# A change to a kernel

A Trainium2 kernel in Tile for eight cores. Each change is traced through the code before it is run; then its result is given, and at the end why.

## The inputs

From the reference program:

~~~python
kernel_name = 'mk_conv_seq_d1_conv_nchw256_124839'
_drawn_inputs = setup_float32
def setup_float32(seed: int = 0):
    np.random.seed(seed)
    _w = jnp.asarray
    def _rec_inputs():
        import jax
        import jax.numpy as jnp
        _gk = jax.random.key(0)
        x = 7.22e-05 + 1 * jax.random.normal(jax.random.fold_in(_gk, 1), (32, 256, 32, 32), jnp.float32)
        return x
    x = _rec_inputs()
    def _L0_conv_setup():
        import jax, jax.numpy as jnp
        import numpy as np
        EPS = 1e-05
        GROUPS = 8
        def group_norm(x, w, b):
            B, C, H, W = x.shape
            xg = x.reshape(B, GROUPS, C // GROUPS, H, W)
            mu = xg.mean(axis=(2, 3, 4), keepdims=True)
            var = xg.var(axis=(2, 3, 4), keepdims=True)
            xn = ((xg - mu) * jax.lax.rsqrt(var + EPS)).reshape(B, C, H, W)
            return xn * w[None, :, None, None] + b[None, :, None, None]
        key = jax.random.key(0)
        ks = jax.random.split(key, 6)
        B, C, H, W = (32, 256, 32, 32)
        x = jax.random.normal(ks[0], (B, C, H, W), dtype=jnp.float32)
        norm_w = jnp.ones((C,), dtype=jnp.float32)
        norm_b = jnp.zeros((C,), dtype=jnp.float32)
        qkv_w = jax.random.normal(ks[1], (3 * C, C), dtype=jnp.float32) * C ** (-0.5)
        proj_w = jax.random.normal(ks[2], (C, C), dtype=jnp.float32) * C ** (-0.5)
        proj_b = jnp.zeros((C,), dtype=jnp.float32)
        return {'x': x, 'norm_w': norm_w, 'norm_b': norm_b, 'qkv_w': qkv_w, 'proj_w': proj_w, 'proj_b': proj_b}
    _L0_conv_all = _L0_conv_setup()
    _L0_conv_in = {k: v for k, v in _L0_conv_all.items() if k in ('norm_w', 'norm_b', 'qkv_w', 'proj_w', 'proj_b', )}
    del _L0_conv_all
    return {
        "x": x,
        "L0_conv_norm_w": _L0_conv_in["norm_w"],
        "L0_conv_norm_b": _L0_conv_in["norm_b"],
        "L0_conv_qkv_w": _L0_conv_in["qkv_w"],
        "L0_conv_proj_w": _L0_conv_in["proj_w"],
        "L0_conv_proj_b": _L0_conv_in["proj_b"],
    }
def setup_float32(seed=0):
    import zlib
    import numpy as np
    out = dict(_drawn_inputs(seed))
    spreads = {'L0_conv_norm_w': (1.0, 0.2), 'L0_conv_norm_b': (0.0, 0.1), 'L0_conv_proj_b': (0.0, 0.1)}
    factors = {}
    for name, (base, spread) in spreads.items():
        noise = np.random.default_rng([zlib.crc32(name.encode()), seed]).standard_normal(out[name].shape)
        drawn = base * np.exp(spread * noise) if base else spread * noise
        out[name] = jnp.asarray(drawn.astype(out[name].dtype))
    for name, factor in factors.items():
        out[name] = (out[name] * factor).astype(out[name].dtype)
    return out
def setup_inputs():
    return {k: jnp.asarray(v).astype(jnp.bfloat16) for k, v in setup_float32(0).items()}
~~~

## The kernel

This version passes the check below.

~~~python
import concourse.bass as bass
import concourse.tile as tile
from concourse import mybir
from concourse.kernels.custom_comms.operand import get_peer_info
from concourse.kernels.custom_comms.mesh import tile_mesh_allgather_device
from concourse.libnrt import ArmIdentity
BF16 = mybir.dt.bfloat16
F32 = mybir.dt.float32
I32 = mybir.dt.int32
ALU = mybir.AluOpType
ACT = mybir.ActivationFunctionType
ENG = mybir.EngineType
AX = mybir.AxisListType
NCORES = 8
C = 256
N = 1024
NIMG = 4
NH = 2
HN = N // NH
CT = 2
MT = N // 128
NS = MT // 2
EPS = 1e-5
SPLIT = (4, 5, 6, 7, 8, 9)
Z_HI = 2.0 ** 60
Z_LO = 2.0 ** -60
def input_shard_spec():
    return {"x": (("core_a", "core_b", "hbm"), None, None, None)}
def _phys_of_logical():
    return {ArmIdentity(k, n=128).logical: ArmIdentity(k, n=128).pa for k in range(128)}
def kernel(tc, ins, outs):
    nc = tc.nc
    x, out = ins["x"], outs[0]
    xv = x.rearrange("b (t p) h w -> b p t (h w)", p=128)
    xd = x.rearrange("b (t p) h w -> b t p (h w)", p=128)
    ov = out.rearrange("b (t p) h w -> b p t (h w)", p=128)
    orv = out.rearrange("(r i) (t p) h w -> i t p r (h w)", p=128, i=NIMG)
    phys = _phys_of_logical()
    blocks = [(i, h, 0, HN) for i in range(NIMG - 1) for h in range(NH)]
    blocks += [(NIMG - 1, h, q0, HN // 2) for h in range(NH) for q0 in (0, HN // 2)]
    NB = len(blocks)
    chunks = [(b, 0, CT) for b in range(NB) if b not in SPLIT]
    chunks += [(b, c2, 1) for b in SPLIT for c2 in range(CT)]
    chunks.sort()
    chunk_of = {(b, c0 + cn - 1): k for k, (b, c0, cn) in enumerate(chunks)}
    with (
        tc.sbuf_pool(name="const", bufs=1) as const,
        tc.sbuf_pool(name="xs", bufs=NIMG) as xs,
        tc.sbuf_pool(name="work", bufs=2) as work,
        tc.sbuf_pool(name="small", bufs=2) as small,
        tc.psum_pool(name="ps_s", bufs=2) as ps_s,
        tc.psum_pool(name="ps_o", bufs=2) as ps_o,
        tc.psum_pool(name="ps_g", bufs=2) as ps_g,
    ):
        recv = const.tile([128, NCORES - 1, NIMG, NH, CT, HN], BF16, name="recv")
        every = const.tile([128, NCORES, 1], F32, name="every")
        bad = const.tile([128, 1], F32, name="bad")
        with (
            tc.collective(
                replica_groups=[list(range(NCORES))], shared_outs=[recv[:], every[:]],
                sems=len(chunks) + 2
            ) as cc,
            tc.manual_schedule(engines={ENG.PE, ENG.DVE, ENG.Activation, ENG.SP, ENG.Pool}),
        ):
            xt = [xs.tile([128, NH, CT, HN], BF16, name="xt") for _ in range(NIMG)]
            wqkv = const.tile([128, 6, C], BF16, name="wqkv")
            wqkv_v = ins["L0_conv_qkv_w"].rearrange("(t p) c -> p t c", p=128)
            wp = const.tile([128, CT, C], BF16, name="wp")
            vecs = const.tile([128, 3, CT], BF16, name="vecs")
            def load_x(eng, i, h):
                eng.dma_start(out=xt[i][:, h], in_=xv[i][:, :, h * HN:(h + 1) * HN])
            nc.scalar.preload_act_table_set("natural_log_exp_and_others")
            for h in range(NH):
                for ct in range(CT):
                    nc.sync.dma_start(out=xt[0][:, h, ct], in_=xv[0][:, ct, h * HN:(h + 1) * HN])
            nc.sync.dma_start(out=wqkv[:, 0:4, :], in_=wqkv_v[:, 0:4, :])
            for k, nm in enumerate(("L0_conv_norm_w", "L0_conv_norm_b", "L0_conv_proj_b")):
                nc.sync.dma_start(
                    out=vecs[:, k, :], in_=ins[nm].rearrange("(t p) -> p t", p=128))
            nc.sync.dma_start(
                out=wp[:], in_=ins["L0_conv_proj_w"].rearrange("(t p) c -> p t c", p=128))
            nc.sync.dma_start(out=wqkv[:, 4:6, :], in_=wqkv_v[:, 4:6, :])
            for i in range(1, NIMG):
                for h in range(NH):
                    load_x(nc.sync, i, h)
            ones = const.tile([128, 512], BF16, name="ones")
            nc.vector.memset(ones[:], 1.0)
            ident = const.tile([128, 128], BF16, name="ident")
            nc.gpsimd.memset(ident[:], 0.0)
            nc.gpsimd.affine_select(
                out=ident[:], in_=ident[:], compare_op=ALU.not_equal, fill=1.0, base=0,
                pattern=[[-1, 128]], channel_multiplier=1)
            gmat = const.tile([128, 128], F32, name="gmat")
            nc.vector.memset(gmat[:], 0.0)
            for g in range(4):
                nc.vector.memset(gmat[32 * g:32 * g + 32, 32 * g:32 * g + 32], 1.0 / 64.0)
            mhalf = const.tile([128, CT], F32, name="mhalf")
            nc.vector.memset(mhalf[:], -0.5)
            zlim = const.tile([128, 2], F32, name="zlim")
            nc.gpsimd.memset(zlim[:, 0:1], -Z_HI)
            nc.gpsimd.memset(zlim[:, 1:2], Z_LO)
            eps = const.tile([128, 1], F32, name="eps")
            nc.gpsimd.memset(eps[:], EPS)
            vecf = const.tile([128, 3, CT], F32, name="vecf")
            def warm(k):
                ps = ps_s.tile([128, 2, HN], F32, name="s")
                for _ in range(k):
                    nc.tensor.matmul(ps[:, 0, :], ones[:, :128], ones[:], start=True, stop=True)
            hs, gs, vs, norms = {}, {}, {}, {}
            def norm_stats(i, h, cts=range(CT)):
                if i not in norms:
                    norms[i] = {"st": small.tile([128, NH, CT, 6], F32, name="st"),
                                "mv": small.tile([128, NH, CT, 2], F32, name="mv")}
                for ct in cts:
                    nc.vector.bn_stats(norms[i]["st"][:, h, ct, :], xt[i][:, h, ct, :])
            def norm_stats_act(i, h, ct):
                mv = norms[i]["mv"]
                junk = small.tile([128, HN], BF16, name="junk")
                nc.scalar.activation(junk[:], xt[i][:, h, ct, :], ACT.Square, scale=HN ** -0.5,
                                     accum_out=mv[:, h, ct, 1:2])
                nc.scalar.activation(junk[:], xt[i][:, h, ct, :], ACT.Identity, scale=1.0 / HN,
                                     accum_out=mv[:, h, ct, 0:1])
            def norm_aggr(h, ct):
                nc.vector.bn_aggr(norms[0]["mv"][:, h, ct], norms[0]["st"][:, h, ct])
            def norm_second(h, ct):
                mv = norms[0]["mv"][:, h, ct]
                nc.vector.scalar_tensor_tensor(mv[:, 1:2], mv[:, 0:1], mv[:, 0:1], mv[:, 1:2],
                                               ALU.mult, ALU.add)
            def norm_pre(i, eng):
                st = norms[i]["st"][:].rearrange("p h t s -> p (h t) s")
                mv = norms[i]["mv"][:].rearrange("p h t s -> p (h t) s")
                for k in range(NH * CT):
                    nc.vector.bn_aggr(mv[:, k, :], st[:, k])
                sq = small.tile([128, NH * CT], F32, name="sq")
                eng.tensor_tensor(sq[:], mv[:, :, 0], mv[:, :, 0], ALU.mult)
                eng.tensor_tensor(mv[:, :, 1], mv[:, :, 1], sq[:], ALU.add)
                mv = norms[i]["mv"]
                eng.tensor_tensor(mv[:, 0], mv[:, 0], mv[:, 1], ALU.add)
            def norm_mm(i, halves=1):
                ps = ps_g.tile([128, CT, 2], F32, name="ps")
                for h in range(halves):
                    nc.tensor.matmul(ps[:].rearrange("p t s -> p (t s)"), gmat[:],
                                     norms[i]["mv"][:, h].rearrange("p t s -> p (t s)"),
                                     start=h == 0, stop=h == halves - 1)
                norms[i]["ps"] = ps
            def norm_post(i, eng):
                gm = small.tile([128, CT, 2], F32, name="gm")
                nc.scalar.copy(gm[:], norms[i]["ps"][:])
                var = small.tile([128, CT], F32, name="var")
                eng.tensor_tensor(var[:], gm[:, :, 0], gm[:, :, 0], ALU.mult)
                eng.tensor_tensor(var[:], gm[:, :, 1], var[:], ALU.subtract)
                eng.tensor_scalar(var[:], var[:], 0.0, EPS, ALU.max, ALU.add)
                rstd = small.tile([128, CT], F32, name="rstd")
                nc.gpsimd.tensor_tensor(rstd[:], var[:], mhalf[:], ALU.pow)
                ab = small.tile([128, 2, CT], F32, name="ab")
                eng.tensor_tensor(ab[:, 0], rstd[:], vecf[:, 0], ALU.mult)
                eng.tensor_tensor(ab[:, 1], gm[:, :, 0], ab[:, 0], ALU.mult)
                eng.tensor_tensor(ab[:, 1], vecf[:, 1], ab[:, 1], ALU.subtract)
                norms[i]["ab"] = ab
                hs[i] = work.tile([128, CT, N], BF16, name="h_sb")
            def norm_post_first():
                gp = norms[0]["ps"]
                var = small.tile([128, CT], F32, name="var")
                sq = small.tile([128, CT], F32, name="sqm")
                nc.scalar.activation(sq[:], gp[:, :, 0], ACT.Square)
                nc.vector.tensor_tensor(var[:], gp[:, :, 1], sq[:], ALU.subtract)
                nc.vector.tensor_scalar(var[:], var[:], 0.0, None, ALU.max)
                lnv = small.tile([128, CT], F32, name="lnv")
                nc.scalar.activation(lnv[:], var[:], ACT.Ln, bias=eps[:])
                rstd = small.tile([128, CT], F32, name="rstd")
                nc.scalar.activation(rstd[:], lnv[:], ACT.Exp, scale=-0.5)
                mw = small.tile([128, CT], F32, name="mw")
                nc.vector.scalar_tensor_tensor(mw[:], gp[:, :, 0], -1.0, vecf[:, 0], ALU.mult,
                                               ALU.mult)
                nc.vector.tensor_copy(msb[:].rearrange("p t c -> p (t c)"), mps[:])
                ab = small.tile([128, 2, CT], F32, name="ab")
                nc.vector.tensor_tensor(ab[:, 0], rstd[:], vecf[:, 0], ALU.mult)
                for ct in range(CT):
                    nc.vector.scalar_tensor_tensor(
                        ab[:, 1, ct:ct + 1], mw[:, ct:ct + 1], rstd[:, ct:ct + 1],
                        vecf[:, 1, ct:ct + 1], ALU.mult, ALU.add)
                norms[0]["ab"] = ab
                hs[0] = work.tile([128, CT, N], BF16, name="h_sb")
            def norm_apply(i, ct, halves, on_act=False):
                ab = norms[i]["ab"]
                h0, h1 = halves
                o = hs[i][:, ct, h0 * HN:h1 * HN].rearrange("p (h n) -> p h n", h=h1 - h0)
                if on_act:
                    nc.scalar.activation(o, xt[i][:, h0:h1, ct, :], ACT.Identity,
                                         scale=ab[:, 0, ct:ct + 1], bias=ab[:, 1, ct:ct + 1])
                else:
                    nc.vector.tensor_scalar(o, xt[i][:, h0:h1, ct, :], ab[:, 0, ct:ct + 1],
                                            ab[:, 1, ct:ct + 1], ALU.mult, ALU.add)
            def gproj(i, k, evac, spare=False):
                if k == 0:
                    gs[i] = work.tile([128, CT, N], BF16, name="g_sb")
                h, c2 = divmod(k, CT)
                ps = (ps_o.tile([128, 512], F32, name="po") if spare else
                      ps_g.tile([128, 512], F32, name="ps"))
                for ct in range(CT):
                    nc.tensor.matmul(ps[:], msb[:, ct, c2 * 128:(c2 + 1) * 128],
                                     hs[i][:, ct, h * HN:(h + 1) * HN],
                                     start=ct == 0, stop=ct == 1)
                evac(gs[i][:, c2, h * HN:(h + 1) * HN], ps[:])
            def vproj(i, k, evac):
                if k == 0:
                    vs[i] = work.tile([128, MT, C], BF16, name="v_sb")
                ps = ps_g.tile([128, 512], F32, name="ps")
                for q in range(2):
                    mt = 2 * k + q
                    for ct in range(CT):
                        nc.tensor.matmul(ps[:, q * C:(q + 1) * C],
                                         hs[i][:, ct, mt * 128:(mt + 1) * 128],
                                         wvp[:, ct, :], start=ct == 0, stop=ct == 1)
                evac(vs[i][:, 2 * k:2 * k + 2, :].rearrange("p m c -> p (m c)"), ps[:])
            pts, pss, rzs, pzs, pos = {}, {}, {}, {}, {}
            def cols(b):
                i, h, q0, w = blocks[b]
                return i, h, slice(q0, q0 + w), w, 1024 // w
            def wide(dt, k, w, size, name):
                t = work.tile([128, size], dt, name=name)
                return t[:, :k * w].rearrange("p (k w) -> p k w", w=w)
            def scores(b, j):
                i, h, qs, w, kt = cols(b)
                if j == 0:
                    pts[b] = wide(BF16, MT, w, MT * HN, "pt")
                pt = pts[b]
                ps = ps_s.tile([128, kt, w], F32, name="s")
                for k in range(kt):
                    mt = kt * j + k
                    for ct in range(CT):
                        nc.tensor.matmul(ps[:, k, :], hs[i][:, ct, mt * 128:(mt + 1) * 128],
                                         gs[i][:, ct, h * HN + qs.start:h * HN + qs.stop],
                                         start=ct == 0, stop=ct == 1)
                nc.scalar.activation(pt[:, kt * j:kt * (j + 1), :], ps[:], ACT.Exp,
                                     scale=C ** -0.5)
            def tree(b, kt):
                while kt > 1:
                    kt //= 2
                    w = cols(b)[3]
                    s1 = wide(BF16, kt, w, HN, "s1")
                    nc.vector.tensor_tensor(s1[:], pss[b][:, 0:kt], pss[b][:, kt:2 * kt], ALU.add)
                    pss[b] = s1
            def keysum(b, j):
                w, kt = cols(b)[3:]
                pt = pts[b]
                if j == 1:
                    pss[b] = wide(BF16, kt, w, N, "sm")
                    nc.vector.tensor_tensor(pss[b][:], pt[:, 0:kt], pt[:, kt:2 * kt], ALU.add)
                elif j > 1:
                    nc.vector.tensor_tensor(pss[b][:], pss[b][:], pt[:, kt * j:kt * (j + 1)],
                                            ALU.add)
                if kt * (j + 1) == MT:
                    tree(b, kt)
            zbad = const.tile([128, NB, 2], F32, name="zbad")
            def zcheck(b):
                pz = pzs[b]
                for k in range(2):
                    junk = small.tile([128, HN], BF16, name="zjunk")
                    nc.scalar.activation(junk[:, :pz.shape[-1]], pz[:], ACT.Relu,
                                         scale=1.0 - 2.0 * k, bias=zlim[:, k:k + 1],
                                         accum_out=zbad[:, b, k:k + 1])
            def zsum(b, more=(), check=True):
                w = cols(b)[3]
                pz = ps_g.tile([128, w], F32, name="ps")
                parts = [pss[b][:, 0], *more]
                for k, part in enumerate(parts):
                    nc.tensor.matmul(pz[:], ones[:, :128], part, start=k == 0,
                                     stop=k == len(parts) - 1)
                lz = wide(F32, 1, w, HN, "lz")[:, 0]
                nc.scalar.activation(lz, pz[:], ACT.Ln)
                rz = wide(F32, 1, w, HN, "rz")[:, 0]
                nc.scalar.activation(rz, lz, ACT.Exp, scale=-1.0)
                rzs[b] = rz
                pzs[b] = pz
                if check:
                    zcheck(b)
            def pv(b, c2, m0, m1):
                i, h, qs, w, kt = cols(b)
                if m0 == 0:
                    pos[b, c2] = ps_o.tile([128, w], F32, name="po")
                for mt in range(m0, m1):
                    nc.tensor.matmul(pos[b, c2][:], vs[i][:, mt, c2 * 128:(c2 + 1) * 128],
                                     pts[b][:, mt, :], start=mt == 0, stop=mt == MT - 1)
            def finish(b, c2, eng=nc.vector):
                i, h, qs, w, kt = cols(b)
                t = wide(F32, 1, w, HN, "t")[:, 0]
                nc.vector.tensor_tensor(t, pos[b, c2][:], rzs[b], ALU.mult)
                o = xt[i][:, h, c2, qs]
                if b < NB - 2:
                    eng.scalar_tensor_tensor(o, t, vecf[:, 2, c2:c2 + 1], o, ALU.add, ALU.add)
                else:
                    eng.tensor_tensor(o, t, xpb[:, c2, qs], ALU.add)
                if (b, c2) in chunk_of:
                    send(chunk_of[b, c2])
            sent = cc.sems[len(chunks) + 1]
            def sends_done():
                for arm in tc.SwitchCoreId([ENG.Pool], n=128):
                    rank = arm.logical % NCORES
                    if rank != 0:
                        p = get_peer_info(arm.pa, phys[arm.logical - rank])
                        cc.wait_inc(sent, len(chunks) * bin(p.peer_dma_mask).count("1"),
                                    acquire_for_writing=[t[:] for t in xt], block_collective=True)
            def send(k):
                b, c0, cn = chunks[k]
                i, h, qs, w, kt = cols(b)
                cs = slice(c0, c0 + cn)
                for arm in tc.SwitchCoreId([ENG.Pool, ENG.SP], n=128):
                    rank = arm.logical % NCORES
                    dst = phys[arm.logical - rank]
                    if rank != 0:
                        p = get_peer_info(arm.pa, dst)
                        cc.remote_dma(
                            recv[:, rank - 1, i, h, cs, qs], xt[i][:, h, cs, qs], remote_sem=cc.sems[k],
                            local_sem=sent, pid=p.peer_pid, routing_id=p.peer_routing_id,
                            dma_engine_mask=p.peer_dma_mask)
                    else:
                        inc = sum(
                            bin(get_peer_info(phys[arm.logical + r], dst).peer_dma_mask).count("1")
                            for r in range(1, NCORES))
                        if k == 0:
                            cc.wait_entry_barrier(synchronizes=[])
                        ohs = slice(h * HN + qs.start, h * HN + qs.stop)
                        if b < NB - 2:
                            nc.sync.dma_start(out=ov[i][:, cs, ohs], in_=xt[i][:, h, cs, qs])
                        cc.wait_inc(cc.sems[k], inc, acquire=[recv[:, :, i, h, cs, qs]])
                        for c2 in range(c0, c0 + cn):
                            nc.sync.dma_start(out=orv[i, c2][:, 1:, ohs],
                                              in_=recv[:, :, i, h, c2, qs])
            act_evac = nc.scalar.copy
            dve_evac = nc.vector.tensor_copy
            warm(9)
            norm_stats(0, 0, (0,))
            norm_stats_act(0, 0, 1)
            norm_aggr(0, 0)
            norm_stats(0, 1, (0,))
            norm_second(0, 0)
            norm_stats(0, 1, (1,))
            norm_aggr(1, 0)
            norm_aggr(1, 1)
            norm_second(1, 0)
            norm_second(1, 1)
            norm_mm(0, NH)
            msb = const.tile([128, CT, C], BF16, name="msb")
            mps = ps_o.tile([128, 512], F32, name="po")
            for ct in range(CT):
                for ot in range(CT):
                    nc.tensor.matmul(mps[:, ct * C:(ct + 1) * C],
                                     wqkv[:, ot, ct * 128:(ct + 1) * 128],
                                     wqkv[:, 2 + ot, :], start=ot == 0, stop=ot == 1)
            nc.vector.tensor_copy(vecf[:], vecs[:])
            norm_post_first()
            wpt = const.tile([128, CT, C], BF16, name="wpt")
            pt_ = ps_g.tile([128, 1024], BF16, name="ps")
            for ot in range(CT):
                for c2 in range(CT):
                    nc.tensor.transpose(pt_[:, (2 * ot + c2) * 128:(2 * ot + c2 + 1) * 128],
                                        wp[:, c2, ot * 128:(ot + 1) * 128], ident[:])
            nc.scalar.copy(wpt[:].rearrange("p t c -> p (t c)"), pt_[:, :512])
            warm(5)
            norm_apply(0, 0, (0, 1))
            norm_apply(0, 1, (0, 1))
            norm_apply(0, 0, (1, 2), on_act=True)
            norm_apply(0, 1, (1, 2))
            for k in range(2):
                gproj(0, k, act_evac if k % 2 else dve_evac)
            wvp = const.tile([128, CT, C], BF16, name="wvp")
            ps = ps_o.tile([128, 512], F32, name="po")
            for ct in range(CT):
                for ot in range(CT):
                    nc.tensor.matmul(ps[:, ct * C:(ct + 1) * C],
                                     wqkv[:, 4 + ot, ct * 128:(ct + 1) * 128],
                                     wpt[:, ot, :], start=ot == 0, stop=ot == 1)
            nc.scalar.copy(wvp[:].rearrange("p t c -> p (t c)"), ps[:])
            for k in range(2, 4):
                gproj(0, k, act_evac if k % 2 else dve_evac, spare=k > 2)
            xpb = const.tile([128, CT, HN], F32, name="xpb")
            for c2 in range(CT):
                nc.gpsimd.tensor_scalar(xpb[:, c2], xt[NIMG - 1][:, NH - 1, c2],
                                        vecf[:, 2, c2:c2 + 1], None, ALU.add)
            for b in range(NB - 1):
                i, h, qs, w, kt = cols(b)
                ns = MT // kt
                nxt = i + 1
                first = h == 0 and qs.start == 0
                for j in range(ns):
                    scores(b, j)
                    if first and nxt < NIMG and j == (2 if b == 0 else 0):
                        norm_mm(nxt)
                        norm_post(nxt, nc.gpsimd)
                    s0, s1 = 4 * j // ns, 4 * (j + 1) // ns
                    for s in range(s0, s1):
                        if first:
                            vproj(i, s, act_evac)
                        elif nxt < NIMG:
                            for k in ((), (0,), (1,), (2, 3))[s] if b == 1 else (s,):
                                gproj(nxt, k, act_evac)
                        if b > 0:
                            c2, q = divmod(s, 2)
                            late = blocks[b - 1][3] < HN
                            if s == 1 and not late:
                                zsum(b - 1)
                            pv(b - 1, c2, q * 4, (q + 1) * 4)
                            if s == 1 and late:
                                zsum(b - 1)
                            if s == 1:
                                finish(b - 1, 0)
                    if first and nxt < NIMG:
                        if b == 0 and j < NH:
                            norm_stats(nxt, j)
                        if b == 0 and j == 1:
                            norm_pre(nxt, nc.gpsimd)
                        if j == 3 or b > 0 and j == 2:
                            for ct in range(CT) if b == 0 else (j - 2,):
                                norm_apply(nxt, ct, (0, NH))
                    elif not first and nxt + 1 < NIMG:
                        if j < NH:
                            norm_stats(nxt + 1, j)
                        elif j == NH:
                            norm_pre(nxt + 1, nc.gpsimd)
                    keysum(b, j)
                if b > 0:
                    finish(b - 1, 1)
            a, b = NB - 2, NB - 1
            half = MT // 2
            scores(b, 0)
            pv(a, 0, 0, MT)
            zsum(a, check=False)
            pss[b] = pts[b][:, :half]
            tree(b, half)
            finish(a, 0)
            scores(b, 1)
            zcheck(a)
            pv(a, 1, 0, MT)
            late = wide(BF16, half // 2, HN // 2, N, "sm")
            nc.vector.tensor_tensor(late, pts[b][:, half:half + half // 2],
                                    pts[b][:, half + half // 2:], ALU.add)
            finish(a, 1)
            pv(b, 0, 0, half)
            zsum(b, [late[:, m] for m in range(half // 2)], check=False)
            pv(b, 0, half, MT)
            finish(b, 0)
            zcheck(b)
            pv(b, 1, 0, MT)
            finish(b, 1)
            for b in (a, b):
                i, h, qs, w, kt = cols(b)
                ohs = slice(h * HN + qs.start, h * HN + qs.stop)
                for c2 in range(CT):
                    nc.scalar.dma_start(out=ov[i][:, c2, ohs], in_=xt[i][:, h, c2, qs])
            nc.vector.tensor_reduce(bad[:], zbad[:], AX.XY, ALU.max)
            cc.remote_dma_broadcast_einops(
                every[:], bad[:], remote_sem=cc.sems[len(chunks)], repeat="R p f -> S p R f")
            sends_done()
            cc.wait_inc(cc.sems[len(chunks)], 16, acquire=[every[:]])
            flag = const.tile([128, 2], F32, name="flag")
            nc.vector.tensor_reduce(flag[:, 0:1], every[:], AX.XY, ALU.max)
            flagi = const.tile([128, 1], I32, name="flagi")
            nc.vector.tensor_scalar(flagi[:], flag[:, 0:1], 0.0, None, ALU.is_gt)
        redo = nc.values_load(flagi[0:1, 0:1], min_val=0, max_val=1,
                              skip_runtime_bounds_check_because="the result of a comparison")
        with tc.If(redo, preferred_fallthrough_block=False):
            flat = recv[:].rearrange("p a b c d e -> p (a b c d e)")
            n = NH * CT * HN
            with tc.For_i(0, NIMG) as img:
                i = 0
                norms.clear()
                xf = xs.tile([128, CT, N], BF16, name="xt")
                xt[i] = xf[:].rearrange("p c (h n) -> p h c n", h=NH)
                for ct in range(CT):
                    nc.gpsimd.dma_start(
                        out=xf[:, ct],
                        in_=xd[bass.ds(img, 1), ct].rearrange("b p n -> p (b n)"))
                for h in range(NH):
                    norm_stats(i, h)
                norm_pre(i, nc.vector)
                norm_mm(i)
                norm_post(i, nc.vector)
                for ct in range(CT):
                    norm_apply(i, ct, (0, NH))
                for k in range(4):
                    gproj(i, k, dve_evac)
                    vproj(i, k, act_evac)
                with tc.For_i(0, N, 128) as q0:
                    qs = bass.ds(q0, 128)
                    ps = ps_s.tile([128, 2, HN], F32, name="s")
                    for k in range(2):
                        for ct in range(CT):
                            nc.tensor.matmul(ps[:, k, :], gs[i][:, ct, qs],
                                             hs[i][:, ct, k * HN:(k + 1) * HN],
                                             start=ct == 0, stop=ct == 1)
                    mx = small.tile([128, 4], F32, name="mx")
                    nc.vector.tensor_reduce(mx[:, 0:1], ps[:], AX.XY, ALU.max)
                    nc.vector.tensor_scalar(mx[:, 1:2], mx[:, 0:1], -(C ** -0.5), None, ALU.mult)
                    p_sb = work.tile([128, N], BF16, name="sm")
                    nc.scalar.activation(p_sb[:], ps[:].rearrange("p k q -> p (k q)"), ACT.Exp,
                                         scale=C ** -0.5, bias=mx[:, 1:2], accum_out=mx[:, 2:3])
                    nc.vector.reciprocal(mx[:, 3:4], mx[:, 2:3])
                    nc.vector.tensor_scalar(p_sb[:], p_sb[:], mx[:, 3:4], None, ALU.mult)
                    pt_ = ps_g.tile([128, N], BF16, name="ps")
                    for mt in range(MT):
                        nc.tensor.transpose(pt_[:, mt * 128:(mt + 1) * 128],
                                            p_sb[:, mt * 128:(mt + 1) * 128], ident[:])
                    pt = wide(BF16, MT, 128, MT * HN, "pt")
                    nc.scalar.copy(pt.rearrange("p m q -> p (m q)"), pt_[:])
                    po = ps_o.tile([128, CT, 128], F32, name="po")
                    for c2 in range(CT):
                        for mt in range(MT):
                            nc.tensor.matmul(po[:, c2], vs[i][:, mt, c2 * 128:(c2 + 1) * 128],
                                             pt[:, mt, :], start=mt == 0, stop=mt == MT - 1)
                        nc.vector.scalar_tensor_tensor(
                            xf[:, c2, qs], po[:, c2], vecf[:, 2, c2:c2 + 1], xf[:, c2, qs],
                            ALU.add, ALU.add)
                nc.gpsimd.tensor_copy(flat[:, bass.ds(img * n, n)],
                                      xf[:].rearrange("p c n -> p (c n)"))
            for i in range(NIMG):
                a = NIMG * n + (i % 3) * NCORES * n
                got = flat[:, a:a + NCORES * n].rearrange("p (r f) -> p r f", r=NCORES)
                tile_mesh_allgather_device(
                    tc, got, flat[:, i * n:(i + 1) * n], "R p f -> S p R f",
                    replica_groups=[list(range(NCORES))])
                got = got.rearrange("p r (c n) -> p r c n", c=CT)
                for c2 in range(CT):
                    nc.gpsimd.dma_start(out=orv[i, c2], in_=got[:, :, c2])
~~~

## The check

Each version is built for the chip and then run in the instruction-level simulator with its race detector on. The run must end, and the outputs must be finite and agree with the reference within bounds. A version can fail by a data race, a semaphore race, a deadlock, NaN or inf, wrong values, a read of memory that it has not written, or a refusal by the build. The simulator fills memory that was never written with NaN and refuses most reads of bytes that still belong to an earlier tile. Tile gives a tile its slot at its first write; tiles of one tag take their slots in the order in which the code first writes them, while other ready work may be reordered; a deadlock over slots is found when the kernel is built.

## Change 1, to the kernel above

~~~diff
--- before.py
+++ after.py
@@ -244,6 +244,15 @@
             def keysum(b, j):
                 w, kt = cols(b)[3:]
                 pt = pts[b]
+                if kt == NS:
+                    first = pss.get(b)
+                    pss[b] = pt[:, kt * j:kt * (j + 1)]
+                    tree(b, kt)
+                    if j == 1:
+                        both = wide(BF16, 1, w, HN, "s2")
+                        nc.vector.tensor_tensor(both, first[:], pss[b][:], ALU.add)
+                        pss[b] = both
+                    return
                 if j == 1:
                     pss[b] = wide(BF16, kt, w, N, "sm")
                     nc.vector.tensor_tensor(pss[b][:], pt[:, 0:kt], pt[:, kt:2 * kt], ALU.add)
@@ -293,6 +302,10 @@
                     eng.tensor_tensor(o, t, xpb[:, c2, qs], ALU.add)
                 if (b, c2) in chunk_of:
                     send(chunk_of[b, c2])
+            def own_store(b, c2):
+                i, h, qs, w, kt = cols(b)
+                nc.scalar.dma_start(out=ov[i][:, c2, h * HN + qs.start:h * HN + qs.stop],
+                                    in_=xt[i][:, h, c2, qs])
             sent = cc.sems[len(chunks) + 1]
             def sends_done():
                 for arm in tc.SwitchCoreId([ENG.Pool], n=128):
@@ -426,10 +439,10 @@
             scores(b, 0)
             pv(a, 0, 0, MT)
             zsum(a, check=False)
-            pss[b] = pts[b][:, :half]
-            tree(b, half)
             finish(a, 0)
+            keysum(b, 0)
             scores(b, 1)
+            own_store(a, 0)
             zcheck(a)
             pv(a, 1, 0, MT)
             late = wide(BF16, half // 2, HN // 2, N, "sm")
@@ -438,16 +451,14 @@
             finish(a, 1)
             pv(b, 0, 0, half)
             zsum(b, [late[:, m] for m in range(half // 2)], check=False)
+            own_store(a, 1)
             pv(b, 0, half, MT)
             finish(b, 0)
             zcheck(b)
+            own_store(b, 0)
             pv(b, 1, 0, MT)
             finish(b, 1)
-            for b in (a, b):
-                i, h, qs, w, kt = cols(b)
-                ohs = slice(h * HN + qs.start, h * HN + qs.stop)
-                for c2 in range(CT):
-                    nc.scalar.dma_start(out=ov[i][:, c2, ohs], in_=xt[i][:, h, c2, qs])
+            own_store(b, 1)
             nc.vector.tensor_reduce(bad[:], zbad[:], AX.XY, ALU.max)
             cc.remote_dma_broadcast_einops(
                 every[:], bad[:], remote_sem=cc.sems[len(chunks)], repeat="R p f -> S p R f")
~~~

### Trace

1. The diff, hunk by hunk.
 - `keysum`: a new branch for `kt == NS`. It touches `pss`, views of `pt`, tag "s1" through `tree`, and a new "work" tag "s2".
 - `own_store`: a new helper that issues an Activation-queue DMA from `xt` to `ov`.
 - Tail, first part: `pss[b] = pts[b][:, :half]; tree(b, half)` becomes `keysum(b, 0)`, moved after `finish(a, 0)`. `own_store(a, 0)` is added after `scores(b, 1)`.
 - Tail, second part: `own_store(a, 1)`, `own_store(b, 0)` and `own_store(b, 1)` replace the closing loop of stores.

2. Which blocks take the branch? `MT = 1024 // 128 = 8` and `NS = 4`. `NB = 6 + 4 = 10`. Blocks 0 to 5 have `w = 512`, `kt = 1024 // w = 2`, so they keep the old path. Blocks 6 to 9 have `w = 256`, `kt = 4`, so they take the new one with `j` 0 and 1. The main loop `range(NB - 1)` calls it with both values of `j` for blocks 6, 7 and 8. Block 9 calls only `keysum(b, 0)`.

3. Shapes on the new path. `pt[:, 0:4]` is [128, 4, 256]. `tree(b, 4)` makes `wide(BF16, 2, 256, HN, "s1")`, 512 columns out of 512, and then `wide(BF16, 1, 256, ...)`. The result is [128, 1, 256]. At `j == 1`, `first` is that tile, `pss[b]` is the second half's [128, 1, 256], and `both` has the same shape. `zsum` reads `pss[b][:, 0]`, which is [128, 256]. All operands are bf16 in SBUF on VectorE, so they are legal. At `j == 0`, `pss.get(b)` gives None, which is never read. Shapes hold.

4. Space for "s2", in bytes per partition.
 - Const: recv 114688, wqkv 3072, wp, ones, msb, wpt and wvp 1024 each, ident 256, gmat 512, xpb 4096, the small ones about 384: 128128.
 - xs: 4 × 4096 = 16384.
 - Work before the change: h_sb, g_sb and v_sb 8192 each, pt 16384, s1 2048, sm 4096, lz, rz and t 4096 each: 59392.
 - Small, two slots each: 4928.
 - The sum is 208832. "s2" adds 2 × 1024 and gives 210880.
 The Trainium skill's SBUF page leaves about 208 KiB, 212992 bytes, so the printed tiles fit. Anything the allgather helper allocates is not printed.

5. Slots of "s1". Tag "s1" sits in `work`, `bufs=2`. How many of its tiles are live at once in block 6? Name them in writing order:
 - `keysum(6, 0)`: A = pt[0:2] + pt[2:4]; B = A[0] + A[1]. `pss[6]` is B.
 - `keysum(6, 1)`: `first = B`; C = pt[4:6] + pt[6:8]; D = C[0] + C[1]; then `both = B + D`.
 A's last reader is the instruction that writes B. C can therefore take A's slot once that instruction is done. At D's first write, C holds one slot and is the operand being read, and B holds the other.

6. Can B's slot come free before D is written? B's accessors are its own write and `nc.vector.tensor_tensor(both, first[:], pss[b][:], ALU.add)`. That add comes after D in program order and also reads D. The release of B depends on all its accessors, so it waits for the add; the add needs D; D needs a slot, and the slots are held by B and by C, which D's own instruction reads. This is a cycle with no outside event to break it.

7. Could another order escape it? DVE is listed in `tc.manual_schedule(engines={... ENG.DVE ...})`, so its order is as written. Even with reordering, `both` truly depends on D by data, and D on C, while B is alive until `both`. Three tiles are needed at once with two slots. Nor does an earlier tile matter: block 5's "s1" tile is read by `zsum(5)`, which block 6 issues at `s == 1` in `j == 0`, before `keysum(6, 0)`, so at best both slots are free at A.

8. Was the old code under the same pressure? Old late blocks made one "sm" tile and ran `tree` once, giving A and B only, with A's last reader being B's writer. Two live tiles matched two slots. The new code keeps the first half's root across a second tree of depth two, which adds the third.

9. Block 9 alone. `keysum(9, 0)` makes two "s1" tiles and returns; the second half still goes through "sm" as `late`, consumed by `zsum`. `zsum(a)` for block 8 would read an "s2" tile written in the loop. No further cycle is seen here.

10. The stores. `own_store(a, 0)` follows `finish(a, 0)`, which writes `xt[i][:, h, 0, qs]` through DVE; Tile tracks that write and makes the DMA wait. `own_store(a, 1)` follows `finish(a, 1)`, `own_store(b, 0)` follows `finish(b, 0)`, and `own_store(b, 1)` follows `finish(b, 1)`. Each region is written before its store and not written again in this section; the remote send only reads it. The same four regions of `ov` are stored as before, and for `b >= NB - 2` `send` issues no own store. An issue placed earlier on the Activation queue may hold later activations, but `zcheck` and `zsum` do not feed the `finish` already issued. These close.

11. Weighing. The stores, shapes and printed space close. The "s1" cycle is met at the first late block, on every schedule, because three simultaneously live tiles share two slots. It should be found when the build allocates slots, before any value is computed. The forecast is a deadlock over the "s1" slots.

Verdict before the run: it deadlocks (chance of passing: 4 in 100).

### Result

The version deadlocked.

~~~text
concourse.bass_interp.DeadlockException: Deadlock detected!
Tile s1_2129 (needed by I-2130, InstTensorTensor from kernel.py::242) is waiting for a slot of tag 's1' (without tag= or offset=, a tile's tag is its name) of pool 'work' (bufs=2); all of that tag's slots are held by s1_2094, s1_2127.
If the tiles on a line above must be live at the same time, raise bufs= for their tag or give some of them another tag.
Core 0, ins I-2132, InstTensorTensor from kernel.py::253 deadlocked waiting for instruction I-2130, InstTensorTensor from kernel.py::242 to complete in instruction I-2132
Core 0, ins I-2134, InstTensorTensor from kernel.py::297 deadlocked waiting for instruction I-2132, InstTensorTensor from kernel.py::253 to start in instruction I-2134
Core 0, ins I-2135, InstTensorScalarPtr from kernel.py::300 deadlocked waiting for instruction I-2134, InstTensorTensor from kernel.py::297 to complete in instruction I-2135
Core 0, ins I-2136, BassTileSwitchBlock from kernel.py::321 deadlocked waiting for instruction I-2135, InstTensorScalarPtr from kernel.py::300 to complete in instruction I-2136
Core 0, ins I-2318, InstMatmult from kernel.py::277 deadlocked waiting for instruction I-2132, InstTensorTensor from kernel.py::253 to complete in instruction I-2318
Core 0, ins I-2320, InstActivation from kernel.py::280 deadlocked waiting for instruction I-2318, InstMatmult from kernel.py::277 to complete in instruction I-2320
Core 0, ins I-2322, InstActivation from kernel.py::282 deadlocked waiting for instruction I-2320, InstActivation from kernel.py::280 to complete in instruction I-2322
Core 0, ins I-2324, InstActivation from kernel.py::269 deadlocked waiting for instruction I-2320, InstActivation from kernel.py::280 to start in instruction I-2324
Core 0, ins I-2324, InstActivation from kernel.py::269 deadlocked waiting for instruction I-2322, InstActivation from kernel.py::282 to start in instruction I-2324
Core 0, ins I-2326, InstActivation from kernels/tile_own_0
~~~

## Trying a fix

Steps 5 to 7 found this fault: D is s1_2129, written by I-2130 at line 242; B and C fit holders s1_2094 and s1_2127; I-2132 at line 253 writes `both`. The message is cut. A repair must keep the roots off C's tag; the idle "sm" costs no space.

~~~diff
--- before.py
+++ after.py
@@ -239,5 +239,6 @@
                     kt //= 2
                     w = cols(b)[3]
-                    s1 = wide(BF16, kt, w, HN, "s1")
+                    size, name = (N, "sm") if kt == 1 and w < HN else (HN, "s1")
+                    s1 = wide(BF16, kt, w, size, name)
                     nc.vector.tensor_tensor(s1[:], pss[b][:, 0:kt], pss[b][:, kt:2 * kt], ALU.add)
                     pss[b] = s1
@@ -250,5 +251,5 @@
                     tree(b, kt)
                     if j == 1:
-                        both = wide(BF16, 1, w, HN, "s2")
+                        both = wide(BF16, 1, w, HN, "s1")
                         nc.vector.tensor_tensor(both, first[:], pss[b][:], ALU.add)
                         pss[b] = both
~~~

Roots B and D fill the two "sm" slots until `both` reads them; A and C are spent before `both` takes an "s1" slot. Block 9's root and `late` also make two "sm" tiles. Dropping "s2" returns the printed total to 208832 bytes. The remaining risk is a hidden fault around the moved stores, each of which still follows its `finish`; it looks small. Chance of passing: 90 in 100.

The patched version passed the check.

The run confirms the slot assignment and the moved stores together, though not on a chip or each hunk alone. The patch cures the cycle and keeps the change's order; it gives up only the new "s2" tag. "A repair must keep the roots off C's tag" asks too much: moving B alone would do. "The idle "sm"" is idle only in blocks 6 to 8; `late` and the recovery's `p_sb` use that tag. No other place needs mending.

## Why change 1 failed

A tile keeps its slot until its last accessor is done, because its release depends on all its accessors; the rule comes from how Tile generates releases, and the message shows only that the slots are held. Before the change, a late block called `tree` once, and the writer of its root was the last reader of the tile before it. Two slots were therefore enough.

On a chip. The build stops while the instructions are being ordered, so no program exists and nothing reaches a chip.

The trace in hindsight. The forecast was right. Steps 5 and 6 decided it, and both hold.

Step 4's "the small ones about 384" is a padded figure. The small const tiles are vecs 12, mhalf 8, zlim 8, eps 4, vecf 24, zbad 80, every 32, bad 4, flag 8 and flagi 4 bytes: 184 unpadded. With each tile padded to a multiple of 32 bytes per partition, zbad takes 96 and the other nine take 32 each, which is 384. The 4928 for the small pool is padded in the same way.

The patched version fits at a printed total of 208832 bytes, with the allgather helper's tiles, which are not printed, on top.

To carry over. When a change holds the result of one pass over a rotating tag while a second pass through the same helper allocates from that tag, count the tiles live at each first write of the second pass, including the one that the instruction reads and the one that it writes, against `bufs`.
